# A change to a kernel

A Trainium2 kernel in raw Bass for eight cores. Each change is traced through the code before it is run; then its result is given, and at the end why.

## The inputs

From the reference program:

~~~python
kernel_name = 'mk_prb_d1_jaxref_2048_6394d0'
~~~

The reference program's inputs, by name, type and shape, before any split over the cores:

~~~text
L0_attn_x: float32 [8, 2048, 2048]
L0_attn_Wq: float32 [2048, 2048]
L0_attn_Wk: float32 [2048, 2048]
L0_attn_Wv: float32 [2048, 2048]
L0_attn_Wo: float32 [2048, 2048]
L0_ffn_ln1_w: float32 [2048]
L0_ffn_ln2_w: float32 [2048]
L0_ffn_Wq: float32 [2048, 2048]
L0_ffn_Wk: float32 [2048, 2048]
L0_ffn_Wv: float32 [2048, 2048]
L0_ffn_Wo: float32 [2048, 2048]
L0_ffn_A: float32 [2048, 16]
L0_ffn_B: float32 [16, 8192]
L0_ffn_W_in_base: float32 [8192, 2048]
L0_ffn_W_up_base: float32 [8192, 2048]
L0_ffn_W_down: float32 [2048, 8192]
~~~

## The kernel

This version passes the check below. Parts that the changes do not touch are left out, as marked.

~~~python
import numpy as np
import ml_dtypes
from contextlib import ExitStack
import concourse.bass as bass
import concourse.mybir as mybir
from concourse.bass_utils import run_bass_kernel_spmd
F32 = mybir.dt.float32
BF16 = mybir.dt.bfloat16
U8 = mybir.dt.uint8
AF = mybir.ActivationFunctionType
ALU = mybir.AluOpType
AX = mybir.AxisListType
D = 2048
NT = 2048
H = 16
HD = 128
FF = 8192
NJ = D // 128
NTB = NT // 512
NFC = FF // 128
RSQ_HD = float(1.0 / np.sqrt(HD))
KB = 1024
# ... lines 23 to 27 left out
def host_prep(inputs):
    f = np.float32
    g = {}
    def t_of(key):
        return np.ascontiguousarray(np.asarray(inputs[key], f).T)
    for nm, key in [("wq1t", "L0_attn_Wq"), ("wk1t", "L0_attn_Wk"), ("wo1t", "L0_attn_Wo"),
                    ("wq2t", "L0_ffn_Wq"), ("wk2t", "L0_ffn_Wk"),
                    ("wint", "L0_ffn_W_in_base"), ("wupt", "L0_ffn_W_up_base"),
                    ("wdnt", "L0_ffn_W_down")]:
        g[nm] = _tile_lhsT(t_of(key))
    g["wv1t"] = _tile_lhsT(t_of("L0_attn_Wv"), bm=256)
    g["wo2t"] = _tile_lhsT(np.asarray(inputs["L0_ffn_Wo"], f))
    g["wv2t"] = np.ascontiguousarray(np.asarray(inputs["L0_ffn_Wv"], f).reshape(H, 128, D))
    A = np.asarray(inputs["L0_ffn_A"], f)
    g["a_t"] = np.ascontiguousarray(A.reshape(NJ, 128, 16).transpose(1, 0, 2).reshape(128, NJ * 16))
    b4 = np.zeros((4, 32, FF), f)
    b4[:, 0:16, :] = np.asarray(inputs["L0_ffn_B"], f)
    g["b_t"] = b4.reshape(128, FF)
    g["ln1t"] = np.ascontiguousarray(np.asarray(inputs["L0_ffn_ln1_w"], f).reshape(NJ, 128).T)
    g["ln2t"] = np.ascontiguousarray(np.asarray(inputs["L0_ffn_ln2_w"], f).reshape(NJ, 128).T)
    half = HD // 2
    theta = 10000.0 ** (-np.arange(half, dtype=np.float64) * 2.0 / HD)
    ang = np.arange(NT, dtype=np.float64)[None, :] * theta[:, None]
    g["ropec"] = np.ascontiguousarray(np.concatenate([np.cos(ang), np.cos(ang)], axis=0).astype(f))
# ... lines 52 to 60 stand in the diff
        self.seen = {}
    def wait_ge(self, sem, value):
        if self.seen.get(sem.name, 0) < value:
            self.e.wait_ge(sem, value)
            self.seen[sem.name] = value
def col0(qb, t):
    return max(0, t - 4 * qb) * 128
class Plan:
# ... lines 69 to 71 left out
        self.bank, self.prev, self.user = {}, {}, {}
        self.pj, self.rope, self.vev, self.fold, self.xt = {}, {}, {}, {}, {}
        self.ev2, self.nm = {}, {}
        self.ring, self.at = [5, 6, 7], 0
# ... lines 76 to 95 left out
    def load(self, slot, after=None):
# ... lines 97 to 104 left out
    def take(self, key, bank=None):
        if bank is None:
            bank = self.ring[self.at % len(self.ring)]
            self.at += 1
        self.bank[key] = bank
        self.prev[key] = self.user.get(bank)
        self.user[bank] = key
    def group(self, key):
# ... lines 113 to 115 left out
        for kinds, table in ((("q", "k"), self.rope), (("v",), self.vev), (("woa", "wva"), self.fold),
                             (("wo1",), self.xt), (("q2", "k2"), self.ev2)):
            if kind in kinds:
                table[key] = len(table) + 1
    def first_attention(self):
# ... lines 121 to 130 stand in the diff
            self.load(self.slot[w], key)
        self.steps1 = [([], [], []) for _ in range(self.nt + LAG)]
# ... lines 133 to 167 left out
        self.ring, self.at = list(range(8)), 0
        for ic in range(16):
            for tb in range(1 if ic < 3 else 0, NTB):
                self.group(("wo1", ic, tb))
            self.load(self.slot["wo1", ic], ("wo1", ic, 3))
        for pr in range(8):
            self.take(("vp", pr))
# ... lines 175 to 182 stand in the diff
            out += [(("v", h, pr), j, 0.5) for pr in range(8) for j in range(2 * NJ)]
        return out
    def length(self, key):
        return 2 * NJ if key[0] == "v" else NJ
# ... lines 187 to 259 left out
def ffn_jobs():
    for hf in range(2):
        for ch in range(2):
            for p in range(16):
                yield "gate", hf, ch, p
                yield "up", hf, ch, p
            for ic in range(16):
                yield "down", hf, ch, ic
JOBS = list(ffn_jobs())
PAIR_JOBS = [n for n, job in enumerate(JOBS) if job[0] != "down"]
# ... lines 270 to 283 stand in the diff
    "fw0 fw1 fw2 fs fp sn fv sg gu dn ob ob0 ob1 ob2 ob3 ob4 ob5"
).split()
def build():
    nc = bass.Bass("TRN2", target_bir_lowering=False)
    din = {}
# ... lines 289 to 294 stand in the diff
        ("wo1t", [16, 128, 2048]), ("wq2t", [16, 128, 2048]), ("wk2t", [16, 128, 2048]),
        ("wo2t", [16, 128, 2048]), ("wv2t", [16, 128, 2048]),
        ("wint", [NFC, 128, 2048]), ("wupt", [NFC, 128, 2048]), ("wdnt", [16, 128, 8192]),
        ("a_t", [128, 256]), ("b_t", [128, FF]), ("ln1t", [128, NJ]), ("ln2t", [128, NJ]),
        ("ropec", [128, NT]), ("ropes", [128, NT]),
# ... lines 300 to 305 stand in the diff
    base_sp = nc.dram_tensor("base_sp", [NJ, NTB, 128, 512], F32, kind="Internal").ap()
    th_sp = nc.dram_tensor("th_sp", [16, 1024], F32, kind="Internal").ap()
# ... lines 308 to 313 left out
    plan = Plan()
    tiles, NTL = plan.tiles, plan.nt
    with ExitStack() as ctx:
        NW = 6
        O_XN, O_AO, O_W = 0, 64 * KB, 128 * KB
        O_C = O_W + NW * 4 * KB
        O_A = O_C + 2 * KB
        O_B = O_A + 32 * KB
        TOTAL = O_B + 21 * KB
        start = (nc.sbuf_base + 31) // 32 * 32
# ... lines 324 to 330 stand in the diff
        TRI = at("tri", 128, BF16, c)
        ONES = at("ones", 128, BF16, c + 256)
# ... lines 333 to 337 left out
        NEGB = at("negb", H, F32, c + 1920)
        ROPEC = at("ropec_s", 2048, F32, O_A)
        ROPES = at("ropes_s", 2048, F32, O_A + 8 * KB)
        T1 = [at(f"tr{i}", 512, F32, O_A + (16 + 2 * i) * KB) for i in range(2)]
        V = [at(f"v{i}", 2048, BF16, O_A + (20 + 4 * i) * KB) for i in range(3)]
        K1 = [at(f"k{i}", 2048, BF16, O_B + 4 * i * KB) for i in range(2)]
# ... lines 344 to 355 stand in the diff
        WVA = at("wva", 4096, BF16, O_W + 16 * KB)
        AREP = at("arep", 2048, F32, O_A + 24 * KB)
        XT = [at(f"xt{i}", 512, F32, O_B + 2 * i * KB) for i in range(4)]
        RX = [at(f"rx{i}", 512, F32, O_A + (16 + 2 * i) * KB) for i in range(2)]
# ... lines 360 to 386 left out
        ps = [ctx.enter_context(nc.psum_tensor(f"ps{i}", [128, 512], F32)) for i in range(8)]
        S = {n: ctx.enter_context(nc.semaphore(f"s_{n}")) for n in SEMS}
# ... lines 389 to 396 left out
        def blk(tb):
            return slice(tb * 512, (tb + 1) * 512)
        def arm_no(h, qb):
            return 2 * (4 * h + qb)
# ... lines 401 to 408 stand in the diff
        base_at, count_n = {}, [0, 0, 0, 0]
        n_early = n_late = 0
        for key in plan.xt:
# ... lines 412 to 432 left out
        def _(e):
            pe = Once(e)
            def bank_free(key):
                old = plan.prev[key]
# ... lines 437 to 444 stand in the diff
                    pe.wait_ge(S["vev"], 2 * plan.vev[old])
                elif k in ("woa", "wva"):
                    pe.wait_ge(S["fold"], plan.fold[old])
                elif k == "wo1":
                    pe.wait_ge(S["xt"], plan.xt[old])
                elif k == "qk":
                    pe.wait_ge(S["sq"], old[1] + 1)
                elif k == "dn":
                    pe.wait_ge(S["arm"], arm_no(old[1], old[2]) + 1)
                elif k == "sv":
                    pe.wait_ge(S["arm"], arm_no(old[1], old[2]) + 2)
                elif k == "vp":
                    pe.wait_ge(S["vpe"], 2 * old[1] + 2)
                elif k in ("q2", "k2"):
                    pe.wait_ge(S["ev2"], plan.ev2[old])
                elif k == "nm":
                    pe.wait_ge(S["nr"], plan.nm[old])
                elif k == "qk2":
                    pe.wait_ge(S["ex"], old[1] + 1)
                elif k == "sv2":
                    pe.wait_ge(S["mod"], mod_no(old[1], old[2]))
# ... lines 466 to 483 stand in the diff
                    bank_free(key)
# ... lines 485 to 491 stand in the diff
                    h, pr = key[1], key[2]
# ... lines 493 to 499 stand in the diff
                    w = weight(("wo2", key[1]))
                    pe.wait_ge(S["at"], 16)
                    m = e.matmul(ps[b][:, 0:16], w[:, j * 128:(j + 1) * 128], AT[:, j * 16:(j + 1) * 16],
                                 start=j == 0, stop=j == NJ - 1)
                elif kind == "wva":
                    h = key[1]
                    w = weight(("wv2", h))
                    pe.wait_ge(S["fold"], plan.fold["woa", h])
                    m = e.matmul(ps[b][:, j * 16:(j + 1) * 16], w[:, j * 128:(j + 1) * 128],
                                 WOA[:, h * 16:(h + 1) * 16], start=True, stop=True)
                else:
                    ic, tb = key[1], key[2]
                    w = weight(("wo1", ic))
                    pe.wait_ge(S["arm"], arm_no(j, tb) + 2)
                    m = e.matmul(ps[b][:], w[:, j * 128:(j + 1) * 128], AO[j][:, blk(tb)],
                                 start=j == 0, stop=j == H - 1)
                if j == plan.length(key) - 1:
                    m.then_inc(S["pj"], 1)
            def poly_qk(i):
                h, qb, t = tiles[i]
                o = col0(qb, t)
                pe.wait_ge(S["rope"], 3 * max(plan.rope["k", h, t // 4], plan.rope["q", h, qb]))
# ... lines 522 to 524 left out
            def poly_sv(i):
                h, qb, t = tiles[i]
                o = col0(qb, t)
                sv, first, last = plan.bank["sv", h, qb], t == 0, t == 4 * qb + 3
# ... lines 529 to 536 left out
                if first:
                    bank_free(("sv", h, qb))
                e.matmul(ps[sv][:, o:512], V[h % 3][:, t * 128:(t + 1) * 128], s4[:, o:512], start=first, stop=last)
# ... lines 540 to 552 stand in the diff
                if i < NTL:
                    poly_qk(i)
                for key, j in mid:
                    proj(key, j)
# ... lines 557 to 564 left out
            for pr in range(8):
                b = plan.bank["vp", pr]
                bank_free(("vp", pr))
                pe.wait_ge(S["fold"], plan.fold["wva", H - 1])
                for u in range(2):
                    k = 2 * pr + u
                    for jc in range(NJ):
                        pe.wait_ge(S["h1"], jc + 1)
# ... lines 573 to 575 left out
            def proj2(key, j):
# ... lines 577 to 581 left out
                if key[0] == "nm":
                    n = plan.nm[key]
                    pe.wait_ge(S["qsq"], n)
                    e.matmul(ps[b][:], ONES[:], QSQ[(n - 1) % 2][:], start=True, stop=True).then_inc(S["nm"], 1)
# ... lines 586 to 600 left out
            def soft_sv(i):
                h, qb, t = tiles[i]
                o = col0(qb, t)
                sv, first, last = plan.bank["sv2", h, qb], t == 0, t == 4 * qb + 3
# ... lines 605 to 715 left out
                else:
                    pair(n, job)
# ... lines 718 to 743 stand in the diff
                act.wait_ge(S["pj"], plan.pj[key])
                for h in (h0, h0 + 1):
                    if h >= 3:
                        act.wait_ge(S["sv"], plan.last_tile(h - 3) + 1)
                    dst = V[h % 3][:, pr * 256:(pr + 1) * 256].rearrange("p (u c) -> p u c", u=2)
                    e.activation(out=dst, in_=src[:, :, (h - h0) * 128:(h - h0 + 1) * 128],
                                 func=AF.Copy).then_inc(S["vev"], 1)
            def ends(units):
                for key, j in units:
                    if key[0] == "v" and j == 2 * NJ - 1:
                        v_copy(key)
# ... lines 755 to 766 stand in the diff
            def poly_pow(i):
                h, qb, t = tiles[i]
# ... lines 769 to 771 left out
                e.activation(out=S4[i % 5][:, o:512], in_=Z[i % 3][:, o:512], func=AF.Square).then_inc(S["pwa"], 1)
            def poly_rec(h, qb):
                n = arm_no(h, qb)
                act.wait_ge(S["arm"], n + 1)
# ... lines 776 to 789 stand in the diff
                    poly_sq(i)
# ... lines 791 to 800 left out
            for pr in range(8):
                act.wait_ge(S["vp"], pr + 1)
                for u in range(2):
                    e.activation(out=vpv[:, 2 * pr + u, :, 0:16],
                                 in_=ps[plan.bank["vp", pr]][:, u * 256:(u + 1) * 256].rearrange(
                                     "p (h c) -> p h c", h=H), func=AF.Copy).then_inc(S["vpe"], 1)
            def norm_end(h):
                act.wait_ge(S["nfd"], 4 * h + 3)
                e.activation(out=NMX[:, 0:1], in_=NMX[:, 0:1], func=AF.Ln).then_inc(S["nfa"], 1)
                act.wait_ge(S["nfa"], 2 * h + 1)
                e.activation(out=NMX[:, 0:1], in_=NMX[:, 0:1], func=AF.Exp, scale=0.5).then_inc(S["nfa"], 1)
# ... lines 812 to 815 left out
            def soft_exp(i):
# ... lines 817 to 824 left out
                e.activation(out=PT[i % 5][:, o:512], in_=ps[QKB2[i % 3]][:, o:512], func=AF.Exp, scale=RSQ_HD,
                             bias=NEGB[:, h:h + 1]).then_inc(S["ex"], 1)
# ... lines 827 to 848 left out
            act.wait_ge(S["mod"], mod_no(H - 1, 3))
            e.activation(out=MOD[0:16, :], in_=MOD[0:16, :], func=AF.Tanh).then_inc(S["th"], 1)
            def snap(k, which, bank):
                act.wait_ge(S["fp"], 7 * k + "431".index(which) + 1)
                e.activation(out=SN[k % 2][which][:], in_=ps[bank][:], func=AF.Copy).then_inc(S["sn"], 1)
            def silu(dst, src):
                e.activation(out=dst, in_=src, func=AF.Silu).then_inc(S["sg"], 1)
# ... lines 856 to 881 left out
        def _(e):
# ... lines 883 to 922 stand in the diff
                p, t1 = ps[plan.bank[key]], T1[(n - 1) % 2]
                dst = qtile(h) if which == "q" else K1[h % 2]
                dve.wait_ge(S["pj"], plan.pj[key])
                dve.wait_ge(S["rc"], 16)
                dve.wait_ge(S["rs"], 16)
                e.tensor_tensor(out=t1[0:64, :], in0=p[64:128, :], in1=ROPES[64:128, blk(tb)], op=ALU.mult)
                e.tensor_tensor(out=t1[64:128, :], in0=p[0:64, :], in1=ROPES[0:64, blk(tb)],
                                op=ALU.mult).then_inc(S["rope"], 1)
                dve.wait_ge(S["rope"], 3 * n - 2)
                e.tensor_tensor(out=p[:], in0=p[:], in1=ROPEC[:, blk(tb)], op=ALU.mult).then_inc(S["rope"], 1)
# ... lines 933 to 938 stand in the diff
                dve.wait_ge(S["pj"], plan.pj[key])
# ... lines 940 to 945 left out
            def wo1_out(key):
# ... lines 947 to 952 left out
                e.tensor_tensor(out=XT[n][:], in0=ps[plan.bank[key]][:], in1=MREP[:, blk(tb)],
                                op=ALU.subtract).then_inc(S["xt"], 1)
# ... lines 955 to 963 left out
            def poly_pow(i):
# ... lines 965 to 968 left out
                e.tensor_tensor(out=S4[i % 5][:, o:512], in0=Z[i % 3][:, o:512], in1=Z[i % 3][:, o:512],
                                op=ALU.mult).then_inc(S["pwd"], 1)
            def poly_out(h, qb, i):
# ... lines 972 to 974 left out
                e.tensor_scalar_max(out=ARM[:], in0=ps[4][:], scalar1=1e-6).then_inc(S["arm"], 1)
# ... lines 976 to 989 stand in the diff
                    dve.wait_ge(S["p2"], 16)
# ... lines 991 to 999 left out
            for ic in range(16):
# ... lines 1001 to 1003 left out
                dve.wait_ge(S["ln1"], 16)
# ... lines 1005 to 1007 left out
                e.scalar_tensor_tensor(out=XN[ic][:], in0=XN[ic][:], scalar=LN1[:, ic:ic + 1], in1=RSHREP[:],
                                       op0=ALU.mult, op1=ALU.mult).then_inc(S["h1"], 1)
            dve.wait_ge(S["pj"], plan.pj["wo1", 15, 3])
            e.memset(vp32[:, 0:4096], ONES_PAIR).then_inc(S["vpm"], 1)
            def q2_out(key):
                which, h, tb = key
# ... lines 1014 to 1018 left out
                e.tensor_copy(out=dst[h % 2][:, blk(tb)], in_=ps[plan.bank[key]][:]).then_inc(S["ev2"], 1)
            def norm_max(key):
                h, col = key[1], key[2]
                dve.wait_ge(S["nm"], plan.nm[key])
                dve.wait_ge(S["nfd"], 4 * h)
                e.reduce_max(out=NMX[:, col:col + 1], in_=ps[plan.bank[key]][:], axis=AX.X).then_inc(S["nr"], 1)
            def norm_end(h):
# ... lines 1026 to 1030 left out
                e.tensor_tensor(out=NMX[:, 0:1], in0=NMX[:, 0:1], in1=NMX[:, 4:5],
                                op=ALU.mult).then_inc(S["nfd"], 1)
# ... lines 1033 to 1151 left out
            def blocks(n, job):
# ... lines 1153 to 1168 left out
                else:
# ... lines 1170 to 1172 left out
                    e.tensor_tensor(out=g0[:, blk(1)], in0=SG["12"][:], in1=b["12"][:],
                                    op=ALU.mult).then_inc(S["gu"], 1)
                    e.tensor_tensor(out=g1[:, blk(0)], in0=SG["21"][:], in1=b["21"][:],
                                    op=ALU.mult).then_inc(S["gu"], 1)
# ... lines 1177 to 1181 left out
                if kind == "up":
                    dve.wait_ge(S["fv"], f + 4)
                    e.tensor_tensor(out=g0[:, blk(0)], in0=SG["11"][:], in1=sn["4"][:],
                                    op=ALU.mult).then_inc(S["gu"], 1)
# ... lines 1186 to 1188 left out
                if kind == "up":
                    dve.wait_ge(S["fv"], f + 6)
                    e.tensor_tensor(out=g1[:, blk(1)], in0=SG["22"][:], in1=sn["3"][:],
                                    op=ALU.mult).then_inc(S["gu"], 1)
# ... lines 1193 to 1215 left out
        def _(e):
            gp = Once(e)
            def wload(name):
# ... lines 1219 to 1236 stand in the diff
                    wload(name)
            def ends(units):
                for key, j in units:
                    if j == plan.length(key) - 1:
                        freed(key)
            def poly_mask(i):
# ... lines 1243 to 1245 left out
                gp.wait_ge(S["tri"], 16)
                if i % 2 == 0:
                    gp.wait_ge(S["pwa"], i // 2 + 1)
                else:
# ... lines 1250 to 1259 stand in the diff
                if 1 <= i <= NTL:
                    h, qb, t = tiles[i - 1]
# ... lines 1262 to 1267 left out
            gp.wait_ge(S["pj"], plan.pj["wo1", 15, 3])
            e.memset(vp32[:, 4096:8192], ONES_PAIR).then_inc(S["vpz"], 1)
            e.memset(vp32[:, 8192:8256], ONES_PAIR).then_inc(S["vpz"], 1)
            for name in plan.frees["vp", 7]:
                gp.wait_ge(S["vp"], 8)
                wload(name)
            n_sq = 0
            def square(key):
                which, h, tb = key
                src = (Q2 if which == "q2" else K2)[h % 2][:, blk(tb)]
                n = plan.ev2[key]
                for k in range(4):
                    gp.wait_ge(S[f"xd{k}"], count_n[k])
                gp.wait_ge(S["ev2"], n)
                gp.wait_ge(S["nm"], n - 2)
                e.tensor_tensor(out=QSQ[(n - 1) % 2][:], in0=src, in1=src, op=ALU.mult).then_inc(S["qsq"], 1)
            def ends2(units):
                for key, j in units:
                    if key[0] in ("q2", "k2") and j == NJ - 1:
                        square(key)
                        for name in plan.frees.get(key, []):
                            gp.wait_ge(S["pj2"], plan.ev2[key])
                            wload(name)
            def soft_mask(i):
# ... lines 1292 to 1294 left out
                gp.wait_ge(S["ex"], i + 1)
                e.tensor_tensor(out=pt[:, o:o + 128], in0=pt[:, o:o + 128], in1=TRI[:],
                                op=ALU.mult).then_inc(S["msk2"], 1)
            def load_first():
                gp.wait_ge(S["pj2"], ALL2)
                for n in range(NR):
                    for u in range(2):
                        src = din["wint" if JOBS[n][0] == "gate" else "wupt"][2 * JOBS[n][3] + u]
                        e.dma_start(out=R[n][:, u * 2048:(u + 1) * 2048], in_=src).then_inc(S[f"fw{n}"], 16)
# ... lines 1304 to 1314 left out
            def load_b(g):
                if g >= 2:
                    gp.wait_ge(S["fp"], 7 * (4 * (g - 2) + 3))
                gp.wait_ge(S[f"bb{g % 2}"], 16 * (g // 2))
                hg = g % 16
                e.dma_start(out=BB[g % 2][:], in_=din["b_t"][:, hg * 512:(hg + 1) * 512]).then_inc(S[f"bb{g % 2}"], 16)
            def load_job(n):
                kind, hf, ch, p = JOBS[n]
                slot = S[f"fw{n % NR}"]
                if n >= NR:
                    if JOBS[n - NR][0] == "down":
                        gp.wait_ge(S["dn"], 2 * DOWN_NO[n - NR] + 2)
                    else:
                        gp.wait_ge(S["fp"], 7 * (PAIR_NO[n - NR] + 1))
                    gp.wait_ge(slot, raw_done(n) - 32)
                for u in range(2):
                    if kind == "down":
                        src = din["wdnt"][p][:, (2 * ch + u) * 2048:(2 * ch + u + 1) * 2048]
                    else:
                        src = din["wint" if kind == "gate" else "wupt"][32 * ch + 2 * p + u]
                    e.dma_start(out=R[n % NR][:, u * 2048:(u + 1) * 2048], in_=src).then_inc(slot, 16)
            gp.wait_ge(S["mod"], mod_no(H - 1, 3))
            gp.wait_ge(S["sv2"], NTL)
# ... lines 1338 to 1345 left out
                    if g < 32:
                        load_b(g)
# ... lines 1348 to 1394 stand in the diff
                e.dma_start(out=AREP[:], in_=rows_sp[0].partition_broadcast(128)).then_inc(S["p2"], 16)
            def base_out(key):
                n, done = base_at[key]
                sp.wait_ge(S["xt"], plan.xt[key])
# ... lines 1399 to 1409 left out
            def residual_load(n):
# ... lines 1411 to 1414 left out
                e.dma_start(out=RX[r][:], in_=xT[ic * 128:(ic + 1) * 128, blk(tb)]).then_inc(S[f"rx{r}"], 16)
# ... lines 1416 to 1423 left out
            def h2_rows(hf):
# ... lines 1425 to 1430 left out
                for i in range(2):
                    sp.wait_ge(S[f"rh{i}"], 16 * hf)
                    e.dma_start(out=RSH[hf][i][:], in_=rows_sp[2, blk(2 * hf + i)].partition_broadcast(128)).then_inc(
                        S[f"rh{i}"], 16)
            def load_piece(kind, j, hf, dst, sem, before):
                jc = j if kind in ("b11", "b12") else 8 + j
# ... lines 1437 to 1492 left out
            for m in range(128):
                if m == 64:
                    for i in range(2):
# ... lines 1496 to 1498 left out
                        e.dma_start(out=THL[0:16, :], in_=th_sp[:, blk(i)]).then_inc(S["thl"], 16)
# ... lines 1500 to 1512 left out
                            n_second += 1
            for r in range(6):
# ... lines 1515 to 1526 stand in the diff
    return np.stack(outs)
~~~

## The check

Each version is built for the chip and then run in the instruction-level simulator with its race detector on. The run must end, and the outputs must be finite and agree with the reference within bounds. A version can fail by a data race, a semaphore race, a deadlock, NaN or inf, wrong values, a read of memory that it has not written, or a refusal by the build. The simulator fills memory that was never written with NaN and refuses most reads of bytes that still belong to an earlier tile.

## Change 1, to the kernel above

~~~diff
--- before.py
+++ after.py
@@ -52,9 +52,10 @@
     g["ropes"] = np.ascontiguousarray(np.concatenate([np.sin(ang), -np.sin(ang)], axis=0).astype(f))
     i = np.arange(128)
     g["trim"] = (i[:, None] <= i[None, :]).astype(f).astype(ml_dtypes.bfloat16)
+    g["ident"] = np.eye(128, dtype=f).astype(ml_dtypes.bfloat16)
     x = np.asarray(inputs["L0_attn_x"], f)
-    xts = [np.ascontiguousarray(x[c].T) for c in range(x.shape[0])]
-    return g, xts
+    xs = [(np.ascontiguousarray(x[c]), np.ascontiguousarray(x[c].T)) for c in range(x.shape[0])]
+    return g, xs
 class Once:
     def __init__(self, e):
         self.e = e
@@ -121,10 +122,11 @@
         self.frees = {}
         for s in range(4):
             self.load(s)
-        for tb in range(NTB):
-            self.take(("stat1", tb), (0, 2)[tb % 2])
-            self.take(("stat2", tb), (1, 3)[tb % 2])
-            for key in self.first_keys(tb):
+        for what, key in LN_ORDER:
+            if what == "turn":
+                for u in range(2):
+                    self.take(("turn", key, u), 2 * (key % 2) + u)
+            elif what == "first":
                 self.group(key)
         for w, key in ((("q1", 0), ("q", 0, 3)), (("k1", 0), ("k", 0, 3)),
                        (("v1", 0, 0), ("v", 0, 7)), (("v1", 0, 1), ("v", 0, 7))):
@@ -175,8 +177,6 @@
         self.load(4, ("vp", 7))
         self.load(5, ("vp", 7))
     rows_step = 40 * (H - 1) + 4 + 3
-    def first_keys(self, tb):
-        return [("q", 0, tb), ("k", 0, tb), ("v", 0, 2 * tb), ("v", 0, 2 * tb + 1)]
     def fill_first(self, h):
         out = [((w, h, tb), j, 1.0) for w in "qk" for tb in range(NTB) for j in range(NJ)]
         if h % 2 == 0:
@@ -270,14 +270,28 @@
 PAIR_NO = {n: k for k, n in enumerate(PAIR_JOBS)}
 DOWN_NO = {n: k for k, n in enumerate(n for n, job in enumerate(JOBS) if job[0] == "down")}
 NR = 3
-LN_ORDER = [("stats", 0), ("row", 0), ("stats", 1), ("norm", 0), ("load", 2), ("row", 1), ("first", 0),
-            ("stats", 2), ("norm", 1), ("load", 3), ("row", 2), ("first", 1), ("stats", 3), ("norm", 2),
-            ("row", 3), ("first", 2), ("norm", 3), ("first", 3)]
+def layernorm_order():
+    for t in range(NT // 128):
+        yield "norm", t
+        if t:
+            yield from turned(t - 1)
+    yield from turned(NT // 128 - 1)
+def turned(t):
+    yield "turn", t
+    if t % 2 == 0 and t:
+        yield "first", ("v", 0, t // 2 - 1)
+    if t % 4 == 0 and t:
+        yield "first", ("q", 0, t // 4 - 1)
+    if t % 4 == 1 and t > 1:
+        yield "first", ("k", 0, t // 4 - 1)
+    if t == NT // 128 - 1:
+        yield from [("first", ("v", 0, 7)), ("first", ("q", 0, 3)), ("first", ("k", 0, 3))]
+LN_ORDER = list(layernorm_order())
 LAG = 3
 QKB2 = (0, 1, 4)
 SEMS = (
-    "tri ln1 ln2 rc rs at const x00 x01 x02 x03 x10 x11 x12 x13 w0 w1 w2 w3 w4 w5 "
-    "xb xs stat row rowa r0 r1 r2 nx xn xo0 xo1 xo2 xo3 "
+    "tri idn ln1 ln2 rc rs at const x0 x1 x2 x3 x4 x5 w0 w1 w2 w3 w4 w5 "
+    "bn bnv std nrm turn rows rowa r0 r1 r2 xn xo0 xo1 xo2 xo3 "
     "pj rope vev fold qk sq pwa pwd msk sv arm rec p0 p1 p2 arep xt xd0 xd1 xd2 xd3 h1 "
     "vpm vpz vp vpe pj2 ev2 qsq nm nr nfd nfa qk2 ex msk2 sv2 rec2 mod rx0 rx1 rb0 rb1 res "
     "rh0 rh1 xi0 xi1 xp0 xp1 xp2 xp3 xp4 xp5 xp6 xp7 h2 m2z bb0 bb1 th ths thl lin m2 "
@@ -289,6 +303,7 @@
     def dram_in(name, shape, dt=F32):
         din[name] = nc.dram_tensor(name, list(shape), dt, kind="ExternalInput").ap()
         return din[name]
+    xN = dram_in("xnat", [NT, D])
     xT = dram_in("xt", [D, NT])
     for n, shape in [
         ("wq1t", [16, 128, 2048]), ("wk1t", [16, 128, 2048]), ("wv1t", [8, 128, 4096]),
@@ -300,6 +315,7 @@
     ]:
         dram_in(n, shape)
     dram_in("trim", [128, 128], BF16)
+    dram_in("ident", [128, 128], BF16)
     outT = nc.dram_tensor("outt", [D, NT], F32, kind="ExternalOutput").ap()
     xn_sp = nc.dram_tensor("xn_sp", [NJ, 128, NT], BF16, kind="Internal").ap()
     rows_sp = nc.dram_tensor("rows_sp", [3, NT], F32, kind="Internal").ap()
@@ -324,7 +340,8 @@
         ctx.enter_context(nc.sbuf_tensor("arena", [128, TOTAL], U8))
         def at(name, cols, dt, off, rows=128):
             return nc.alloc_sbuf_tensor_at(name, [rows, cols], dt, offset=start + off)
-        XN = [at(f"xn{j}", 2048, BF16, O_XN + j * 4 * KB) for j in range(NJ)]
+        XNALL = at("xn", NJ * 2048, BF16, O_XN)
+        XN = [XNALL[:, j * 2048:(j + 1) * 2048] for j in range(NJ)]
         AO = [at(f"ao{j}", 2048, BF16, O_AO + j * 4 * KB) for j in range(H)]
         W = [at(f"w{j}", 2048, BF16, O_W + j * 4 * KB) for j in range(NW)]
         c = O_C
@@ -344,12 +361,18 @@
         S4 = [at(f"sa{i}", 512, BF16, O_B + (8 + i) * KB) for i in range(5)]
         Z = [at(f"z{i}", 512, F32, O_B + (13 + 2 * i) * KB) for i in range(3)]
         ARM = at("arm", 512, F32, O_B + 19 * KB)
-        XF = [[at(f"xf{p}{g}", 2048, F32, O_AO + (32 * p + 8 * g) * KB) for g in range(4)] for p in range(2)]
-        RSM = [(at("rsa", 512, F32, O_A + 28 * KB), at("mra", 512, F32, O_A + 30 * KB)),
-               (at("rsb", 512, F32, O_B + 4 * KB), at("mrb", 512, F32, O_B + 6 * KB))]
-        XB = [at(f"xb{i}", 512, BF16, O_B + (13 + i) * KB) for i in range(4)]
-        XS = [at(f"xs{i}", 512, BF16, O_B + (8 + i) * KB) for i in range(4)]
-        TV = [at("tva", 512, F32, O_B + 17 * KB), at("tvb", 512, F32, O_B + 19 * KB)]
+        XF = [at(f"xf{i}", 2048, F32, O_AO + 8 * i * KB) for i in range(6)]
+        XM = [at(f"xm{i}", 2048, BF16, O_AO + (48 + 4 * i) * KB) for i in range(3)]
+        c = O_AO + 60 * KB
+        IDENT = at("ident_s", 128, BF16, c)
+        BNS = [at(f"bns{i}", 24, F32, c + 256 + 96 * i) for i in range(2)]
+        MV = at("mv", 32, F32, c + 448)
+        VE = at("ve", 16, F32, c + 576)
+        NM = at("nm", 16, F32, c + 640)
+        RS = at("rs16", 16, F32, c + 704)
+        NB = at("nb16", 16, F32, c + 768)
+        MR = at("mr16", 16, F32, c + 832)
+        RSH16 = at("rsh16", 16, F32, c + 896)
         Q0 = at("q0", 2048, BF16, O_W + 5 * 4 * KB)
         RSHREP = at("rshrep", 2048, F32, O_A)
         MREP = at("mrep", 2048, F32, O_A + 8 * KB)
@@ -401,8 +424,10 @@
         def mod_no(h, qb):
             n = 4 * h + qb
             return n + 1 if h == 0 else 4 + 2 * (n - 4) + 2
-        def x_done(tb):
-            return 16 * (tb // 2 + 1)
+        NTT = NT // 128
+        def x_done(t):
+            return 16 * (t // 6 + 1)
+        xnv = XNALL[:].rearrange("p (j t) -> p j t", j=NJ)
         def res_store(ic, tb):
             n = 4 * ic + tb
             return S[f"rb{n % 2}"], 16 * (2 * (n // 2) + 2)
@@ -437,8 +462,8 @@
                 if old is None:
                     return
                 k = old[0]
-                if k in ("stat1", "stat2"):
-                    pe.wait_ge(S["row"], 8 * old[1] + 3)
+                if k == "turn":
+                    pe.wait_ge(S["xn"], 2 * old[1] + old[2] + 1)
                 elif k in ("q", "k"):
                     pe.wait_ge(S["rope"], 3 * plan.rope[old])
                 elif k == "v":
@@ -466,18 +491,16 @@
             def weight(name):
                 pe.wait_ge(S[f"w{plan.slot[name]}"], plan.wval[name])
                 return W[plan.slot[name]]
-            def stats(tb):
-                s1, s2 = plan.bank["stat1", tb], plan.bank["stat2", tb]
-                pe.wait_ge(S["const"], 1)
-                bank_free(("stat1", tb))
-                bank_free(("stat2", tb))
-                for jc in range(NJ):
-                    n = tb * NJ + jc
-                    pe.wait_ge(S["xb"], n + 1)
-                    e.matmul(ps[s1][:], ONES[:], XB[jc % 4][:], start=jc == 0, stop=jc == NJ - 1)
-                    pe.wait_ge(S["xs"], n + 1)
-                    e.matmul(ps[s2][:], ONES[:], XS[jc % 4][:], start=jc == 0,
-                             stop=jc == NJ - 1).then_inc(S["stat"], 1)
+            def turn(t):
+                pe.wait_ge(S["idn"], 16)
+                pe.wait_ge(S["nrm"], t + 1)
+                for u in range(2):
+                    bank_free(("turn", t, u))
+                    p = ps[plan.bank["turn", t, u]][:].bitcast(BF16)
+                    for j in range(8):
+                        m = e.transpose(p[:, j * 128:(j + 1) * 128],
+                                        XM[t % 3][:, (8 * u + j) * 128:(8 * u + j + 1) * 128], IDENT[:])
+                    m.then_inc(S["turn"], 1)
             def proj(key, j):
                 kind, b = key[0], plan.bank[key]
                 if j == 0:
@@ -485,7 +508,7 @@
                 if kind in ("q", "k"):
                     w = weight(plan.weight_of(key))
                     tb = key[2]
-                    pe.wait_ge(S["xn"], tb * NJ + 4 * (j // 4) + 4)
+                    pe.wait_ge(S["xn"], 2 * (4 * tb + 3) + j // 8 + 1)
                     m = e.matmul(ps[b][:], w[:, j * 128:(j + 1) * 128], XN[j][:, blk(tb)],
                                  start=j == 0, stop=j == NJ - 1)
                 elif kind == "v":
@@ -493,7 +516,7 @@
                     u, jc = j // NJ, j % NJ
                     t = 2 * pr + u
                     w = weight(("v1", h // 2, jc // 8))
-                    pe.wait_ge(S["xn"], t // 4 * NJ + 4 * (jc // 4) + 4)
+                    pe.wait_ge(S["xn"], 2 * t + jc // 8 + 1)
                     m = e.matmul(ps[b][:, u * 256:(u + 1) * 256], XN[jc][:, t * 128:(t + 1) * 128],
                                  w[:, (jc % 8) * 256:(jc % 8 + 1) * 256], start=jc == 0, stop=jc == NJ - 1)
                 elif kind == "woa":
@@ -540,13 +563,12 @@
                 if first:
                     bank_free(("dn", h, qb))
                 e.matmul(ps[4][:, o:512], ONES[:], s4[:, o:512], start=first, stop=last).then_inc(S["sv"], 1)
-            for what, tb in LN_ORDER:
-                if what == "stats":
-                    stats(tb)
+            for what, key in LN_ORDER:
+                if what == "turn":
+                    turn(key)
                 elif what == "first":
-                    for key in plan.first_keys(tb):
-                        for j in range(plan.length(key)):
-                            proj(key, j)
+                    for j in range(plan.length(key)):
+                        proj(key, j)
             for i, (pre, mid, post) in enumerate(plan.steps1):
                 for key, j in pre:
                     proj(key, j)
@@ -718,26 +740,30 @@
         @block.scalar
         def _(e):
             act = Once(e)
-            e.dma_start(out=ROPEC[:], in_=din["ropec"]).then_inc(S["rc"], 16)
-            e.dma_start(out=ROPES[:], in_=din["ropes"]).then_inc(S["rs"], 16)
-            def stats(tb):
-                for jc in range(NJ):
-                    n, g, r = tb * NJ + jc, jc // 4, jc % 4
-                    src = XF[tb % 2][g][:, r * 512:(r + 1) * 512]
-                    act.wait_ge(S[f"x{tb % 2}{g}"], x_done(tb))
-                    act.wait_ge(S["stat"], n - 3)
-                    e.activation(out=XB[r][:], in_=src, func=AF.Copy).then_inc(S["xb"], 1)
-                    e.activation(out=XS[r][:], in_=src, func=AF.Square).then_inc(S["xs"], 1)
-            def row(tb):
-                rs, tv = RSM[tb % 2][0], TV[tb % 2]
-                act.wait_ge(S["row"], 8 * tb + 4)
-                e.activation(out=rs[:], in_=rs[:], func=AF.Ln).then_inc(S["rowa"], 1)
-                act.wait_ge(S["rowa"], 4 * tb + 1)
-                e.activation(out=rs[:], in_=rs[:], func=AF.Exp, scale=-0.5).then_inc(S["rowa"], 1)
-                act.wait_ge(S["row"], 8 * tb + 8)
-                e.activation(out=tv[:], in_=tv[:], func=AF.Ln).then_inc(S["rowa"], 1)
-                act.wait_ge(S["rowa"], 4 * tb + 3)
-                e.activation(out=tv[:], in_=tv[:], func=AF.Exp, scale=-0.5).then_inc(S["rowa"], 1)
+            def norm(t):
+                rs = RS[:, t:t + 1]
+                act.wait_ge(S["bnv"], 2 * t + 2)
+                e.activation(out=rs, in_=VE[:, t:t + 1], func=AF.Ln).then_inc(S["std"], 1)
+                act.wait_ge(S["std"], 3 * t + 1)
+                e.activation(out=rs, in_=rs, func=AF.Exp, scale=-0.5).then_inc(S["std"], 1)
+                act.wait_ge(S["std"], 3 * t + 2)
+                e.activation(out=NB[:, t:t + 1], in_=NM[:, t:t + 1], func=AF.Copy, scale=rs).then_inc(S["std"], 1)
+                act.wait_ge(S["std"], 3 * t + 3)
+                act.wait_ge(S[f"x{t % 6}"], x_done(t))
+                act.wait_ge(S["turn"], 2 * (t - 2))
+                e.activation(out=XM[t % 3][:], in_=XF[t % 6][:], func=AF.Identity, scale=rs,
+                             bias=NB[:, t:t + 1]).then_inc(S["nrm"], 1)
+            def turned_copy(t):
+                for u in range(2):
+                    act.wait_ge(S["turn"], 2 * t + u + 1)
+                    p = ps[plan.bank["turn", t, u]][:].bitcast(BF16)
+                    e.activation(out=xnv[:, 8 * u:8 * u + 8, t * 128:(t + 1) * 128],
+                                 in_=p.rearrange("p (j t) -> p j t", j=8), func=AF.Copy).then_inc(S["xn"], 1)
+            def second_std():
+                act.wait_ge(S["rows"], 4)
+                e.activation(out=RSH16[:], in_=RSH16[:], func=AF.Ln).then_inc(S["rowa"], 1)
+                act.wait_ge(S["rowa"], 1)
+                e.activation(out=RSH16[:], in_=RSH16[:], func=AF.Exp, scale=-0.5).then_inc(S["rowa"], 1)
             def v_copy(key):
                 h0, pr = key[1], key[2]
                 src = ps[plan.bank[key]][:].rearrange("p (u c) -> p u c", u=2)
@@ -755,12 +781,9 @@
             def poly_sq(i):
                 h, qb, t = tiles[i]
                 o = col0(qb, t)
-                if i < 3:
-                    for r in range(3):
-                        act.wait_ge(S[f"r{r}"], 64)
-                elif (i - 3) % 2 == 0:
+                if i >= 3 and (i - 3) % 2 == 0:
                     act.wait_ge(S["pwa"], (i - 3) // 2 + 1)
-                else:
+                elif i >= 3:
                     act.wait_ge(S["pwd"], (i - 3) // 2 + 1)
                 act.wait_ge(S["qk"], i + 1)
                 e.activation(out=Z[i % 3][:, o:512], in_=ps[i % 2][:, o:512], func=AF.Square).then_inc(S["sq"], 1)
@@ -776,14 +799,14 @@
                 e.activation(out=ARM[:], in_=ARM[:], func=AF.Ln).then_inc(S["rec"], 1)
                 act.wait_ge(S["rec"], n + 1)
                 e.activation(out=ARM[:], in_=ARM[:], func=AF.Exp, scale=-1.0).then_inc(S["rec"], 1)
-            for what, tb in LN_ORDER:
-                if what == "stats":
-                    stats(tb)
-                elif what == "row":
-                    row(tb)
-                elif what == "first":
-                    for pr in (2 * tb, 2 * tb + 1):
-                        v_copy(("v", 0, pr))
+            for what, key in LN_ORDER:
+                if what == "norm":
+                    norm(key)
+                elif what == "turn":
+                    turned_copy(key)
+                elif key[0] == "v":
+                    v_copy(key)
+            second_std()
             for i, (pre, mid, post) in enumerate(plan.steps1):
                 ends(pre)
                 if i < NTL:
@@ -883,40 +906,25 @@
             dve = Once(e)
             e.memset(ONES[:], 1.0).then_inc(S["const"], 1)
             e.memset(AT[:], 0.0).then_inc(S["const"], 1)
-            def row(tb):
-                rs, mr = RSM[tb % 2]
-                tv = TV[tb % 2]
-                s1, s2 = plan.bank["stat1", tb], plan.bank["stat2", tb]
-                n = 8 * tb
-                dve.wait_ge(S["stat"], NJ * (tb + 1))
-                if tb >= 2:
-                    for r in range(3):
-                        dve.wait_ge(S[f"r{r}"], 16 * (tb - 1))
-                    dve.wait_ge(S["xn"], NJ * (tb - 1))
-                e.tensor_scalar_mul(out=mr[:], in0=ps[s1][:], scalar1=1.0 / D).then_inc(S["row"], 1)
-                dve.wait_ge(S["row"], n + 1)
-                e.tensor_tensor(out=tv[:], in0=mr[:], in1=mr[:], op=ALU.mult).then_inc(S["row"], 1)
-                dve.wait_ge(S["row"], n + 2)
-                e.scalar_tensor_tensor(out=tv[:], in0=ps[s2][:], scalar=1.0 / D, in1=tv[:], op0=ALU.mult,
-                                       op1=ALU.subtract).then_inc(S["row"], 1)
-                dve.wait_ge(S["row"], n + 3)
-                e.tensor_scalar_add(out=rs[:], in0=tv[:], scalar1=1e-5).then_inc(S["row"], 1)
-                dve.wait_ge(S["rowa"], 4 * tb + 2)
-                e.tensor_tensor(out=mr[:], in0=mr[:], in1=rs[:], op=ALU.mult).then_inc(S["row"], 1)
-                e.tensor_tensor(out=tv[:], in0=tv[:], in1=rs[:], op=ALU.mult).then_inc(S["row"], 1)
-                dve.wait_ge(S["row"], n + 6)
-                e.tensor_tensor(out=tv[:], in0=tv[:], in1=rs[:], op=ALU.mult).then_inc(S["row"], 1)
-                dve.wait_ge(S["row"], n + 7)
-                e.tensor_scalar_add(out=tv[:], in0=tv[:], scalar1=1e-6).then_inc(S["row"], 1)
-            def norm(tb):
-                rs = RSM[tb % 2][0]
-                dve.wait_ge(S["rowa"], 4 * tb + 2)
-                dve.wait_ge(S["stat"], NJ * (tb + 1))
-                for jc in range(NJ):
-                    g, r = jc // 4, jc % 4
-                    src = XF[tb % 2][g][:, r * 512:(r + 1) * 512]
-                    dve.wait_ge(S[f"x{tb % 2}{g}"], x_done(tb))
-                    e.tensor_tensor(out=src, in0=src, in1=rs[:], op=ALU.mult).then_inc(S["nx"], 1)
+            def stats(t):
+                x, bns = XF[t % 6], BNS[t % 2]
+                dve.wait_ge(S[f"x{t % 6}"], x_done(t))
+                for q in range(4):
+                    e.bn_stats(out=bns[:, 6 * q:6 * q + 6], in_=x[:, q * 512:(q + 1) * 512]).then_inc(S["bn"], 1)
+                dve.wait_ge(S["bn"], 5 * t + 4)
+                e.bn_aggr(out=MV[:, 2 * t:2 * t + 2], in_=bns[:]).then_inc(S["bn"], 1)
+                dve.wait_ge(S["bn"], 5 * t + 5)
+                e.tensor_scalar_add(out=VE[:, t:t + 1], in0=MV[:, 2 * t + 1:2 * t + 2], scalar1=1e-5).then_inc(S["bnv"], 1)
+                e.tensor_scalar_mul(out=NM[:, t:t + 1], in0=MV[:, 2 * t:2 * t + 1], scalar1=-1.0).then_inc(S["bnv"], 1)
+            def rows():
+                dve.wait_ge(S["std"], 3 * NTT)
+                e.tensor_scalar_mul(out=MR[:], in0=NB[:], scalar1=-1.0).then_inc(S["rows"], 1)
+                e.tensor_tensor(out=RSH16[:], in0=MV[:].rearrange("p (t c) -> p t c", c=2)[:, :, 1], in1=RS[:],
+                                op=ALU.mult).then_inc(S["rows"], 1)
+                dve.wait_ge(S["rows"], 2)
+                e.tensor_tensor(out=RSH16[:], in0=RSH16[:], in1=RS[:], op=ALU.mult).then_inc(S["rows"], 1)
+                dve.wait_ge(S["rows"], 3)
+                e.tensor_scalar_add(out=RSH16[:], in0=RSH16[:], scalar1=1e-6).then_inc(S["rows"], 1)
             def rope(key):
                 which, h, tb = key
                 n = plan.rope[key]
@@ -933,6 +941,9 @@
                 dve.wait_ge(S["rope"], 3 * n - 1)
                 if which == "k" and h >= 2:
                     dve.wait_ge(S["qk"], plan.last_tile(h - 2) + 1)
+                if which == "q" and h == H - 1:
+                    for r in range(3):
+                        dve.wait_ge(S[f"r{r}"], 16)
                 e.tensor_tensor(out=dst[:, blk(tb)], in0=p[:], in1=t1[:], op=ALU.add).then_inc(S["rope"], 1)
             def fold(key):
                 h, p = key[1], ps[plan.bank[key]]
@@ -976,14 +987,13 @@
                 dve.wait_ge(S["rec"], n + 2)
                 e.tensor_tensor(out=AO[h][:, blk(qb)], in0=ps[plan.bank["sv", h, qb]][:], in1=ARM[:],
                                 op=ALU.mult).then_inc(S["arm"], 1)
-            for what, tb in LN_ORDER:
-                if what == "row":
-                    row(tb)
-                elif what == "norm":
-                    norm(tb)
-                elif what == "first":
-                    rope(("q", 0, tb))
-                    rope(("k", 0, tb))
+            stats(0)
+            for what, key in LN_ORDER:
+                if what == "norm" and key + 1 < NTT:
+                    stats(key + 1)
+                elif what == "first" and key[0] != "v":
+                    rope(key)
+            rows()
             for i, (pre, mid, post) in enumerate(plan.steps1):
                 ends(pre)
                 if i == plan.rows_step:
@@ -1219,18 +1229,11 @@
                 slot = plan.slot[name]
                 gp.wait_ge(S[f"w{slot}"], plan.wval[name] - 16)
                 e.dma_start(out=W[slot][:], in_=weight_src(name)).then_inc(S[f"w{slot}"], 16)
-            for s in range(4):
+            for s, x in ((2, 0), (3, 0), (0, 2), (1, 2)):
+                gp.wait_ge(S[f"x{x}"], 16)
                 wload(plan.weights[s])
             gp.wait_ge(S["const"], 2)
             e.dma_start(out=AT[:, 0:256], in_=din["a_t"]).then_inc(S["at"], 16)
-            def norm(tb):
-                mr = RSM[tb % 2][1]
-                gp.wait_ge(S["row"], 8 * tb + 5)
-                for jc in range(NJ):
-                    src = XF[tb % 2][jc // 4][:, (jc % 4) * 512:(jc % 4 + 1) * 512]
-                    gp.wait_ge(S["nx"], tb * NJ + jc + 1)
-                    e.tensor_tensor(out=XN[jc][:, blk(tb)], in0=src, in1=mr[:],
-                                    op=ALU.subtract).then_inc(S["xn"], 1)
             def freed(key):
                 for name in plan.frees.get(key, []):
                     gp.wait_ge(S["pj"], plan.pj[key])
@@ -1250,10 +1253,7 @@
                     gp.wait_ge(S["pwd"], i // 2 + 1)
                 e.tensor_tensor(out=s4[:, o:o + 128], in0=s4[:, o:o + 128], in1=TRI[:],
                                 op=ALU.mult).then_inc(S["msk"], 1)
-            for what, tb in LN_ORDER:
-                if what == "norm":
-                    norm(tb)
-            for key in plan.first_keys(3):
+            for key in (("v", 0, 7), ("q", 0, 3), ("k", 0, 3)):
                 freed(key)
             for i, (pre, mid, post) in enumerate(plan.steps1):
                 ends(pre)
@@ -1348,47 +1348,45 @@
         @block.sync
         def _(e):
             sp = Once(e)
+            def load_x(t):
+                if t >= 6:
+                    sp.wait_ge(S["nrm"], t - 5)
+                    sp.wait_ge(S[f"x{t % 6}"], x_done(t - 6))
+                e.dma_start(out=XF[t % 6][:], in_=xN[t * 128:(t + 1) * 128, :]).then_inc(S[f"x{t % 6}"], 16)
+            load_x(0)
+            e.dma_start(out=IDENT[:], in_=din["ident"]).then_inc(S["idn"], 16)
+            for t in range(1, 5):
+                load_x(t)
+            e.dma_start(out=ROPEC[:], in_=din["ropec"]).then_inc(S["rc"], 16)
+            e.dma_start(out=ROPES[:], in_=din["ropes"]).then_inc(S["rs"], 16)
+            for t in range(5, NTT):
+                load_x(t)
             e.dma_start(out=TRI[:], in_=din["trim"]).then_inc(S["tri"], 16)
             e.dma_start(out=LN1[:], in_=din["ln1t"]).then_inc(S["ln1"], 16)
             e.dma_start(out=LN2[:], in_=din["ln2t"]).then_inc(S["ln2"], 16)
-            def load_x(tb):
-                for g in range(4):
-                    if tb >= 2:
-                        sp.wait_ge(S["xn"], (tb - 2) * NJ + 4 * g + 4)
-                        sp.wait_ge(S[f"x{tb % 2}{g}"], x_done(tb - 2))
-                    e.dma_start(out=XF[tb % 2][g][:].rearrange("p (j t) -> p j t", j=4),
-                                in_=xT[g * 512:(g + 1) * 512, blk(tb)].rearrange("(j p) t -> p j t", p=128)
-                                ).then_inc(S[f"x{tb % 2}{g}"], 16)
-            def rows_out(tb):
-                (rs, mr), tv = RSM[tb % 2], TV[tb % 2]
-                sp.wait_ge(S["r0"], 16 * tb)
-                sp.wait_ge(S["rowa"], 4 * tb + 2)
-                e.dma_start(out=rows_sp[0:1, blk(tb)], in_=rs[0:1, :]).then_inc(S["r0"], 16)
-                sp.wait_ge(S["r1"], 16 * tb)
-                sp.wait_ge(S["row"], 8 * tb + 5)
-                e.dma_start(out=rows_sp[1:2, blk(tb)], in_=mr[0:1, :]).then_inc(S["r1"], 16)
-                sp.wait_ge(S["r2"], 16 * tb)
-                sp.wait_ge(S["rowa"], 4 * tb + 4)
-                e.dma_start(out=rows_sp[2:3, blk(tb)], in_=tv[0:1, :]).then_inc(S["r2"], 16)
+            def rows_out():
+                sp.wait_ge(S["std"], 3 * NTT)
+                e.dma_start(out=rows_sp[0].rearrange("(t p) -> p t", p=128), in_=RS[:],
+                            allow_slow_non_contiguous=True).then_inc(S["r0"], 16)
+                sp.wait_ge(S["rows"], 1)
+                e.dma_start(out=rows_sp[1].rearrange("(t p) -> p t", p=128), in_=MR[:],
+                            allow_slow_non_contiguous=True).then_inc(S["r1"], 16)
+                sp.wait_ge(S["rowa"], 2)
+                e.dma_start(out=rows_sp[2].rearrange("(t p) -> p t", p=128), in_=RSH16[:],
+                            allow_slow_non_contiguous=True).then_inc(S["r2"], 16)
             def xn_out(tb):
+                sp.wait_ge(S["xn"], 8 * (tb + 1))
                 for jc in range(NJ):
                     r = jc % 4
-                    sp.wait_ge(S["xn"], tb * NJ + 4 * (jc // 4) + 4)
                     sp.wait_ge(S[f"xo{r}"], 16 * (4 * tb + jc // 4))
                     e.dma_start(out=xn_sp[jc][:, blk(tb)], in_=XN[jc][:, blk(tb)]).then_inc(S[f"xo{r}"], 16)
-            load_x(0)
-            load_x(1)
-            for what, tb in LN_ORDER:
-                if what == "row":
-                    rows_out(tb)
-                elif what == "norm":
-                    xn_out(tb)
-                elif what == "load":
-                    load_x(tb)
+            for tb in range(NTB):
+                xn_out(tb)
+            rows_out()
             def load_rows():
                 sp.wait_ge(S["rope"], 3 * plan.rope["k", H - 1, 3])
                 for r in range(3):
-                    sp.wait_ge(S[f"r{r}"], 64)
+                    sp.wait_ge(S[f"r{r}"], 16)
                 e.dma_start(out=RSHREP[:], in_=rows_sp[2].partition_broadcast(128)).then_inc(S["p0"], 16)
                 e.dma_start(out=MREP[:], in_=rows_sp[1].partition_broadcast(128)).then_inc(S["p1"], 16)
                 sp.wait_ge(S["sv"], plan.last_tile(14) + 1)
@@ -1515,12 +1513,12 @@
                 sp.wait_ge(S[f"ob{r}"], 16 * 2 * len(range(r, 128, 6)))
     return nc
 def kernel(**inputs):
-    g, xts = host_prep(inputs)
+    g, xs = host_prep(inputs)
     nc = build()
     in_maps = []
     for c in range(8):
         m = dict(g)
-        m["xt"] = xts[c]
+        m["xnat"], m["xt"] = xs[c]
         in_maps.append(m)
     res = run_bass_kernel_spmd(nc, in_maps, core_ids=list(range(8)))
     outs = [np.ascontiguousarray(np.asarray(r["outt"], np.float32).T) for r in res.results]
~~~

### Trace

1. Hunks in order.
 - Host: `ident` added, `xs` pairs x and its transpose.
 - Plan: `stat1/stat2` takes become `("turn", t, u)` on banks `2*(t%2)+u`; groups follow `LN_ORDER`; `first_keys` removed.
 - `LN_ORDER` rebuilt per 128-token tile; semaphore names changed.
 - Inputs `xnat`, `ident`.
 - SBUF: `XNALL`; `XF` six slots, `XM` three, small tiles at `O_AO+60KB`; `RSM`, `XB`, `XS`, `TV` removed.
 - PE: `turn`, new `xn` thresholds, `stats` and its `const` wait removed.
 - ACT: `norm`, `turned_copy`, `second_std`; rope table loads and `r` waits removed.
 - DVE: `stats`, `rows`; an `r` wait in `rope`.
 - GpSimd: weight order, `norm` removed.
 - SP: new loads, `rows_out`, `xn_out`.

2. Layout. XF covers 6*8 = 48 KB, XM 48 to 60 KB, and the small tiles start at 60 KB: IDENT 256 bytes, BNS 256..448, MV 448..576, VE..640, NM..704, RS..768, NB..832, MR..896, RSH16..960. All lie inside AO[15]'s 4 KB with no overlap among themselves. Total space does not grow.

3. Does the new order cover all first groups? t=2,4,..,14 give v 0..6; t=4,8,12 give q 0..2; t=5,9,13 give k 0..2; t=15 gives v7, q3, k3. Plan, PE, ACT and DVE iterate the same list, so `pj`, `rope` and `vev` numbers match issue order.

4. `xn` counts. ACT increments once per (t,u), value 2t+u+1. q of tb=0 waits up to 2*3+1+1 = 8, tb=3 up to 32. v pr=0 waits 2*1+1+1 = 4. `xn_out(tb)` waits 8(tb+1). Every token tile used is covered, and u=j//8 matches columns `8*u..8*u+8` of `xnv`.

5. PSUM. A turn writes eight [128,128] bf16 blocks: 1024*2 = 2048 bytes, one bank. The Trainium skill (PSUM) says a bf16 transpose writes pairs into aligned words and never accumulates; here the runs are unit step and even, so each element lands at its own address. Reading bf16 from PSUM on ACT is allowed. Reuse: turn(2,0) on bank 0 waits through `bank_free` for `xn` ≥ 2*0+0+1, the copy of turn(0,0). ACT reads another bank than the one being written. Later users of banks 0 to 3 meet the same `k == "turn"` branch. The `bank_free` call for "qk" is left out; the sv one is printed.

6. XM and XF reuse. `norm(3)` waits `turn` ≥ 2, the end of turn(0), before rewriting XM[0]; `norm(15)` waits 26, turn(12), same slot 0. `load_x(6)` waits `nrm` ≥ 1, norm(0), and `x0` ≥ 16. Could bn_stats still be reading XF[0]? norm(0) waits `bnv` ≥ 2, which DVE raises after stats(0). Closed. One slot has one load in flight, so no `x` wait is met by mixed increments; GpSimd's waits on `x0` and `x2` ≥ 16 hold once the first load has landed.

7. DVE stats. Five `bn` increments per tile: 5t+4 precedes `bn_aggr`, 5t+5 precedes reads of MV. Chunks are 512 columns, output 6 each, 24 in all. BNS[t%2] reuse follows the waited aggregate of tile t-1. Var+1e-5 goes to VE, -mean to NM.

8. ACT norm. Three `std` increments per tile: Ln, Exp with scale -0.5, then NB = -mean*rs, each waited before the next use. XM = rs*x + NB is the normalised row. Scale and bias are [128,1] fp32 operands, which the Trainium skill (ScalarE) permits. Values agree with the removed mr/rs path.

9. Second row. MR = mean*rs, RSH16 = var*rs*rs + 1e-6, then Ln and Exp(-0.5). Waits `rows` 2, 3, 4 and `rowa` 1 order each step. The stores use index t*128+p, matching the token order of `rows_sp`, and wait `std` 48, `rows` 1, `rowa` 2. `load_rows` then needs each `r` ≥ 16, matching one 16 increment each. Whether `allow_slow_non_contiguous` is accepted by the builder rests on the library; nothing printed speaks against it.

10. Is there a cycle? ACT: norm(0), norm(1), copy(0), norm(2), copy(1), norm(3), copy(2), v_copy(0). PE: turn(0), turn(1), turn(2), v0. v0 needs `xn` 4, given by copy(1), and w2, w3, loaded after x0. DVE issues rope(q0) after stats(6); q0 needs `xn` 8 and pj, both ahead of norm(7). Ring: v0 on 5, v1 on 6, q0 on 7, k0 on 5 after `vev` 2, which v_copy(0) gives earlier. SP loads the rope tables before load_x(6) can block. No cycle.

11. The removed `pe.wait_ge(S["const"], 1)`: is ONES read unordered? The memset is DVE's first instruction; the first ONES matmul follows poly_qk, which waits on `rope`, raised by later DVE operations. The Trainium skill (PSUM) calls the VectorE queue strict FIFO. The passing rope also covers its two t1 writes by one increment on the second. The memset is therefore before the PE read.

12. Removed `r` waits in `poly_sq`: they guarded TV under Z. TV is gone, and nothing of the new layout lies in O_B. RSM at `O_A+28KB` under V is gone too.

13. AO over the new buffers. AO[0] is written after `arm`/`rec` of head 0, long after all norms, chained through ACT. XM under AO[12..14] was last read by turn(15), before `pj` values DVE has waited on. RS, MR and RSH16 are read by the row DMAs; DVE waits `r0..r2` ≥ 16 in rope for q of head 15, ahead of head 15's `poly_out`. IDENT's last reader is turn(15). Closed.

14. Weights: order 2, 3, 0, 1 with `plan.weights[s]` keeps slot names; each slot's first load has threshold 0. Freed keys v7, q3, k3 follow `pj` order. Semaphores: x names 8 to 6, `idn` +1, the rest 10 to 11, so the total is unchanged. `xT` remains for the residual and is still supplied. Slices of `XNALL` accept the `[:]` and `blk` uses printed; left-out uses of old names cannot be checked.

15. Weighing: no fault was found. The riskiest new access is the row statistics living under AO[15], closed by `dve.wait_ge(S[f"r{r}"], 16)` in `rope`; second is the dropped `const` wait, closed by DVE order and the `rope` wait. Remaining doubt lies in builder acceptance of the new operands. The forecast is a pass.

Verdict before the run: it passes the check (chance of passing: 80 in 100).

### Result

The version passed the check. It also gave the right result on a Trainium2 chip.

## Why change 1 passed

A near version read memory that it had not written, or went out of bounds:

~~~text
RuntimeError: Attempt to read data for sbuf tensor xn0_43 (id: 7) accessed memory that's potentially conflicting with
  - xnall_126 (line 342, 
~~~

From that version to this one:

~~~diff
--- before.py
+++ after.py
@@ -304,5 +304,5 @@
         din[name] = nc.dram_tensor(name, list(shape), dt, kind="ExternalInput").ap()
         return din[name]
-    xN = dram_in("xn", [NT, D])
+    xN = dram_in("xnat", [NT, D])
     xT = dram_in("xt", [D, NT])
     for n, shape in [
@@ -341,5 +341,6 @@
         def at(name, cols, dt, off, rows=128):
             return nc.alloc_sbuf_tensor_at(name, [rows, cols], dt, offset=start + off)
-        XN = [at(f"xn{j}", 2048, BF16, O_XN + j * 4 * KB) for j in range(NJ)]
+        XNALL = at("xn", NJ * 2048, BF16, O_XN)
+        XN = [XNALL[:, j * 2048:(j + 1) * 2048] for j in range(NJ)]
         AO = [at(f"ao{j}", 2048, BF16, O_AO + j * 4 * KB) for j in range(H)]
         W = [at(f"w{j}", 2048, BF16, O_W + j * 4 * KB) for j in range(NW)]
@@ -373,5 +374,4 @@
         MR = at("mr16", 16, F32, c + 832)
         RSH16 = at("rsh16", 16, F32, c + 896)
-        XNALL = at("xnall", 16 * 2048, BF16, O_XN)
         Q0 = at("q0", 2048, BF16, O_W + 5 * 4 * KB)
         RSHREP = at("rshrep", 2048, F32, O_A)
@@ -1519,5 +1519,5 @@
     for c in range(8):
         m = dict(g)
-        m["xn"], m["xt"] = xs[c]
+        m["xnat"], m["xt"] = xs[c]
         in_maps.append(m)
     res = run_bass_kernel_spmd(nc, in_maps, core_ids=list(range(8)))
~~~

The place where this version could most easily have broken is the normalised activation region at `O_XN`. It is now written through one strided view over all sixteen blocks, `xnv = XNALL[:].rearrange("p (j t) -> p j t", j=NJ)`, and read block by block through the slices `XN[j]`: in columns `blk(tb)` by the q and k projections and by `xn_out`, and in columns `t * 128:(t + 1) * 128` by the v projections.

The lines that keep it right are `XNALL = at("xn", NJ * 2048, BF16, O_XN)` and `XN = [XNALL[:, j * 2048:(j + 1) * 2048] for j in range(NJ)]`: one allocation, with the blocks as slices of it.

The near version made `xn0` and the rest with separate `at(...)` calls and a second tensor `xnall` at the same offset. Its message names a read of `xn0_43` against `xnall_126`. The copies wrote the bytes under `xnall`, so the first read under `xn0`, likely a projection matmul or an `xn_out` store, met bytes belonging to another tensor. The rule is the simulator's, given by the check and the message: it refuses most reads of bytes under another tensor than the one that last wrote them. The semaphores were not the fault.

The same near diff renames the DRAM input to `xnat`. That no two tensors then share the name `xn` is a likely reason; no message shows it.

Order is kept by `xn`: each copy adds one, and `pe.wait_ge(S["xn"], 2 * (4 * tb + 3) + j // 8 + 1)` covers all four token tiles.

The trace in hindsight. The forecast was right, but the alias that broke the near version was barely tested. Step 14 touches it only as "Slices of `XNALL` accept the `[:]` and `blk` uses printed"; it never asks under which name the bytes are written and read. Steps 4, 5 and 6 decide the ordering: their counts 8, 32, 4, 2 and 26 recount correctly.

Step 14's semaphore count holds: `xb xs stat row rowa r0 r1 r2 nx xn` (10) become `bn bnv std nrm turn rows rowa r0 r1 r2 xn` (11), the x names go from 8 to 6 and `idn` is added, so the total is unchanged.

The pass settles the doubt on `allow_slow_non_contiguous`. Step 5 left the "qk" `bank_free` unseen.

To carry over. When a change in raw Bass writes a region through one wide view and reads it in blocks, check that the blocks are slices of the same allocation, since the simulator refuses most reads through one tensor of bytes that were last written through another tensor placed over them.
